# A change to a kernel

A Trainium2 kernel in Tile for eight cores. Each change is traced through the code before it is run; then its result is given, and at the end why.

## The inputs

From the reference program:

~~~python
kernel_name = 'mk_prb_d1_jaxref_r8_148c53'
~~~

The reference program's inputs, by name, type and shape, before any split over the cores:

~~~text
L0_attn_x: bfloat16 [8, 256, 256]
L0_attn_w_qkv: bfloat16 [768, 256]
L0_attn_b_qkv: bfloat16 [768]
L0_attn_w_o: bfloat16 [256, 256]
L0_attn_b_o: bfloat16 [256]
L0_ffn_gate_w: bfloat16 [64, 256]
L0_ffn_w_gate_up: bfloat16 [64, 352, 256]
L0_ffn_w_down: bfloat16 [64, 256, 176]
L0_ffn_ws_gate_up: bfloat16 [704, 256]
L0_ffn_ws_down: bfloat16 [256, 352]
~~~

## The kernel

This version passes the check below. Parts that the changes do not touch are left out, as marked.

~~~python
import concourse.bass as bass
from concourse import mybir
from concourse.libnrt import PhysicalAddress, get_dma_mask_from_physical, logical_to_physical_core_id
BF = mybir.dt.bfloat16
F32 = mybir.dt.float32
ALU = mybir.AluOpType
AF = mybir.ActivationFunctionType
ET = mybir.EngineType
GROUPS = [list(range(8))]
C = 48
NSL = 8 * C
BIG = 3.0e38
def input_shard_spec():
    ax = ("core_a", "core_b", "hbm")
    return {
        "L0_attn_x": (ax, None, None),
    }
def kernel(tc, ins, outs):
    Kern(tc, ins, outs[0]).run()
class Kern:
    def __init__(self, tc, ins, out):
        self.tc, self.nc, self.ins, self.out = tc, tc.nc, ins, out
    def f(self):
        return self.ps.tile([128, 512], F32, name="psb", tag="b")
    plan = ""
    def bank(self):
        w, self.plan = self.plan[:1] or "t", self.plan[1:]
        return w
    def b(self):
        w = self.bank()
        if w == "a":
            return self.accf.bitcast(BF)
        if w == "s":
            return self.ps.tile([128, 1024], BF, name="psh", tag="b")
        return self.pt.tile([128, 1024], BF, name="ptb", tag="t")
    def ft(self):
        w = self.bank()
        if w == "a":
            return self.accf
        if w == "s":
            return self.f()
        return self.pt.tile([128, 512], F32, name="ptf", tag="t")
    def warm(self, n):
        for _ in range(n):
            self.nc.tensor.matmul(self.accf, self.ones[:], self.wz[:], start=True, stop=True)
    def cp(self, eng, o, i):
        if eng is self.nc.scalar:
            eng.copy(o, i)
        else:
            eng.tensor_copy(o, i)
    def tile(self, shape, dt, name):
        return self.sb.tile(shape, dt, name=name)
    def loads(self):
        nc, ins, tile = self.nc, self.ins, self.tile
        S, A = nc.sync, nc.scalar
        self.x = tile([128, 2, 256], BF, "x")
        S.dma_start(out=self.x[:], in_=ins["L0_attn_x"].rearrange("o (t p) f -> p (o t) f", p=128))
        self.gw = tile([64, 256], BF, "gw")
        S.dma_start(out=self.gw[:], in_=ins["L0_ffn_gate_w"][:, :])
        self.wqkv = tile([128, 6, 256], BF, "wqkv")
        wq = ins["L0_attn_w_qkv"].rearrange("(t p) f -> p t f", p=128)
        S.dma_start(out=self.wqkv[:], in_=wq)
        bq = ins["L0_attn_b_qkv"]
        self.bqk16 = tile([128, 4], BF, "bqk16")
        self.wgu = ins["L0_ffn_w_gate_up"].rearrange("e (u r) f -> r e u f", u=2)
        self.wd = ins["L0_ffn_w_down"].rearrange("e (p i) f -> p e i f", i=2)
        self.wguA = tile([112, 8, 2, 256], BF, "wguA")
        self.wguB = tile([128, 8, 256], BF, "wguB")
        self.wdn = tile([128, 8, 2, 176], BF, "wdn")
        S.dma_start(out=self.bqk16[:], in_=bq[0:512].rearrange("(t p) -> p t", p=128))
        base = S.partition_id() * 8
        for ep in range(4):
            self.load_pair(base, ep)
            if ep == 0:
                self.bv = tile([128, 256], BF, "bv")
                self.load_slices(base)
                S.dma_start(out=self.bv[:], in_=bq[512:768].rearrange("(o f) -> o f", o=1).broadcast_to([128, 256]))
        self.bo = tile([128, 256], BF, "bo")
        S.dma_start(out=self.bo[:], in_=ins["L0_attn_b_o"].rearrange("(o f) -> o f", o=1).broadcast_to([128, 256]))
    def load_slices(self, base):
        ins, S = self.ins, self.nc.sync
        self.wss = self.tile([128, 864], BF, "wss")
        self.wsgs, self.wos, self.wsds = self.wss[0:88, 0:256], self.wss[0:32, 256:512], self.wss[0:32, 512:864]
        S.dma_start(out=self.wsgs, in_=ins["L0_ffn_ws_gate_up"][bass.ds(base * 11, 88)])
        S.dma_start(out=self.wos, in_=ins["L0_attn_w_o"][bass.ds(base * 4, 32)])
        S.dma_start(out=self.wsds, in_=ins["L0_ffn_ws_down"][bass.ds(base * 4, 32)])
    def load_pair(self, base, ep):
        S = self.nc.sync
        e2 = slice(2 * ep, 2 * ep + 2)
        src = bass.ds(base + 2 * ep, 2)
        for u in range(2):
            S.dma_start(out=self.wguA[:, e2, u], in_=self.wgu[0:112, src, u])
        for u in range(2):
            S.dma_start(out=self.wguB[64 * u:64 * u + 64, e2], in_=self.wgu[112:176, src, u])
        S.dma_start(out=self.wdn[:, e2], in_=self.wd[:, src])
    def consts(self):
        nc, tile = self.nc, self.tile
        P, V = nc.gpsimd, nc.vector
        self.ones = tile([128, 128], BF, "ones")
        V.memset(self.ones[:], 1.0)
        self.scre = tile([128, 2], F32, "scre")
        V.memset(self.scre[:], 0.0)
        self.nc.scalar.activation(self.scre[:], self.scre[:], AF.Exp)
        self.wz = tile([128, 512], BF, "wz")
        V.memset(self.wz[:], 0.0)
        self.mhalf = tile([128, 2], F32, "mhalf")
        V.memset(self.mhalf[:], -0.5)
        self.Lx = tile([128, 2, 66], F32, "Lx")
        V.memset(self.Lx[:, :, 64:66], BIG)
        self.vaug = tile([128, 2, 16, 17], BF, "vaug")
        V.memset(self.vaug[:, :, :, 16:17], 1.0)
        self.ident = tile([128, 128], BF, "ident")
        P.affine_select(out=self.ident[:], in_=self.ones[:], compare_op=ALU.is_equal, fill=0.0, base=0,
                        pattern=[[-1, 128]], channel_multiplier=1)
        self.pidx = tile([128, 2], mybir.dt.int32, "pidx")
        P.iota(self.pidx[:], pattern=[[16, 2]], base=0, channel_multiplier=1)
        self.cvi = tile([128, 2], mybir.dt.int32, "cvi")
        P.iota(self.cvi[:], pattern=[[128, 2]], base=0, channel_multiplier=1)
        self.tri = tile([128, 128], BF, "tri")
        P.affine_select(out=self.tri[:], in_=self.ones[:], compare_op=ALU.is_gt, fill=0.0, base=0,
                        pattern=[[1, 128]], channel_multiplier=-1)
        self.iota = tile([128, 32, 8], BF, "iota")
        P.iota(self.iota[:], pattern=[[1, 32], [0, 8]], base=-64, channel_multiplier=0,
               allow_small_or_imprecise_dtypes=True)
    def consts2(self):
        nc, tile = self.nc, self.tile
        P = nc.gpsimd
# ... lines 128 to 131 left out
        P.memset(self.cv[:], -64.0)
        self.at = tile([128, 2, 16, 16], BF, "at")
        P.memset(self.at[:], 0.0)
        self.a1 = [tile([128, C, 8], BF, "a1_%d" % i) for i in range(3)]
        for a1 in self.a1:
            P.memset(a1[0:64], 0.0)
    def parity(self):
        V, tile = self.nc.vector, self.tile
        pm = tile([128, 2], mybir.dt.int32, "pmi")
        V.tensor_scalar(pm[:], self.pidx[:], 16, None, ALU.bitwise_and)
        self.par = tile([128, 2], F32, "par")
        V.tensor_scalar(self.cvi[:], self.cvi[:], 3, None, ALU.arith_shift_right)
        self.cvf = tile([128, 2], F32, "cvf")
        V.tensor_copy(self.cvf[:], self.cvi[:])
        V.tensor_scalar(self.par[:], pm[:], 1.0 / 16.0, None, ALU.mult)
    def logits(self):
        nc, tile = self.nc, self.tile
        V, A, P, T = nc.vector, nc.scalar, nc.gpsimd, nc.tensor
        p1, p2 = self.b(), self.b()
# ... lines 151 to 171 left out
    def stats(self):
        nc, tile = self.nc, self.tile
        V, P = nc.vector, nc.gpsimd
        st6 = tile([128, 2, 6], F32, "st6")
        self.mv = mv = tile([128, 2, 2], F32, "mv")
        for t in range(2):
            V.bn_stats(st6[:, t], self.x[:, t])
        for t in range(2):
            V.bn_aggr(mv[:, t], st6[:, t])
    def stats_b(self):
        nc, tile, mv = self.nc, self.tile, self.mv
        V, P = nc.vector, nc.gpsimd
        var2 = tile([128, 2], F32, "var2")
        V.tensor_scalar(var2[:], mv[:, :, 1], 1e-5, None, ALU.add)
        self.nm = nm = tile([128, 2], F32, "nm")
        V.tensor_scalar(nm[:], mv[:, :, 0], -1.0, None, ALU.mult)
        self.rstd = rstd = tile([128, 2], F32, "rstd")
        P.tensor_tensor(rstd[:], var2[:], self.mhalf[:], ALU.pow)
    def topk(self):
        nc, tile = self.nc, self.tile
        V, A, pl, nm = nc.vector, nc.scalar, self.pl, self.nm
# ... lines 193 to 212 left out
    def positions(self):
        nc, tile = self.nc, self.tile
        V, T, M = nc.vector, nc.tensor, self.M
# ... lines 216 to 227 left out
        self.S = tile([128, 2, 8, 32, 8], BF, "S")
    def onehot(self, jp):
        js = slice(2 * jp, 2 * jp + 2)
        for t in range(2):
            self.nc.vector.tensor_tensor(self.S[:, t, js], self.posm[:, t, js].unsqueeze(2).broadcast_to([128, 2, 32, 8]),
                                         self.iota[:].unsqueeze(1).broadcast_to([128, 2, 32, 8]), ALU.is_equal)
    def overflow(self):
        V, tile = self.nc.vector, self.tile
        self.over = tile([128, 3, 64], F32, "over")
        V.tensor_tensor(self.over[:], self.pp[:, 128:320].rearrange("p (a b) -> p a b", a=3), self.thr[:], ALU.is_gt)
        self.ovft = tile([128, 1], F32, "ovft")
        self.ovf = self.ovft[:]
    def exps(self):
        A, tile = self.nc.scalar, self.tile
        self.E = tile([128, 2, 64], F32, "E")
        self.Z = tile([128, 2], F32, "Z")
        for t in range(2):
            A.activation(self.E[:, t], self.Lx[:, t, 0:64], AF.Exp, bias=self.nb[:, t:t + 1], scale=self.rstd[:, t:t + 1],
                         accum_out=self.Z[:, t:t + 1])
    def weights(self):
        V, tile = self.nc.vector, self.tile
        over = self.over
        sm = tile([128, 2], F32, "sm")
        self.EM = EM = tile([128, 2, 64], F32, "EM")
        for t in range(2):
            V.scalar_tensor_tensor(EM[:, t], self.E[:, t], 0.0, self.M[:, t], ALU.add, ALU.mult, accum_out=sm[:, t:t + 1])
        V.reduce_max(self.ovf, over[:].rearrange("p a b -> p (a b)"), axis=mybir.AxisListType.X)
        den = tile([128, 2], F32, "den")
        V.scalar_tensor_tensor(den[:], self.Z[:], 1e-20, sm[:], ALU.mult, ALU.add)
        self.rden = tile([128, 2], F32, "rden")
        ok = tile([128, 1], F32, "ok")
        V.tensor_scalar(ok[:], self.ovf, -1.0, 1.0, ALU.mult, ALU.add)
        V.reciprocal(self.rden[:], den[:])
        self.rok = tile([128, 2], F32, "rok")
        V.tensor_scalar(self.rok[:], self.rden[:], ok[:, 0:1], None, ALU.mult)
    def weights_b(self):
        V, tile, EM, rok = self.nc.vector, self.tile, self.EM, self.rok
        self.W = tile([128, 2, 8, 8], BF, "W")
        for t in range(2):
            V.tensor_scalar(self.W[:, t].rearrange("p j d -> p d j"), EM[:, t].rearrange("p (d j) -> p d j", d=8),
                            rok[:, t:t + 1], None, ALU.mult)
    def gather(self, jp, engs, units=(0, 1, 2, 3), warm=0, pool=None):
        T = self.nc.tensor
        for u in units:
            jj, h = u // 2, u % 2
            j = 2 * jp + jj
            pg = (pool or self.f)()
            if u == 0:
                self.warm(warm)
            for t in range(2):
                T.matmul(pg[:, t * 128:t * 128 + 256], self.xn[:, t, h * 128:h * 128 + 128],
                         self.S[:, t, j].rearrange("p c d -> p (c d)"), start=(t == 0), stop=(t == 1),
                         skip_group_check=True)
            self.cp(engs[u], self.xs[:, jp, :, h, jj, :].rearrange("p d c -> p c d"),
                    pg[:, 0:NSL].rearrange("p (c d) -> p c d", c=C))
    def send_x(self, jp):
        cc = self.cc
        inc = cc.remote_dma_broadcast_einops(
            self.xr[:, jp].rearrange("p r h j c -> p r (h j c)"), self.xs[:, jp].rearrange("p d h j c -> p d (h j c)"),
            remote_sem=cc.sems[jp], rearrange="R p S f -> S p R f")
        cc.wait_inc(cc.sems[jp], inc, acquire=[self.xr[:, jp]])
    def slots_by_row(self):
        T, V, S = self.nc.tensor, self.nc.vector, self.nc.sync
        p1 = self.b()
        for w, src in enumerate((self.posm, self.W)):
            T.transpose(p1[:, w * 128:w * 128 + 128], src[:].rearrange("p t j d -> p (t j d)"), self.ident[:])
        pw = self.tile([128, 2, 128], BF, "pw")
        V.tensor_copy(pw[:], p1[:, 0:256].rearrange("p (a b) -> p a b", a=2))
        scr = self.dr.tile([8, 16, 256], BF, name="scr")
        S.dma_start(out=scr[:].rearrange("d a f -> a d f"), in_=pw[:].rearrange("p w m -> p (w m)"))
        self.PW = [self.tile([128, 2, 2, 2, 128], BF, "PW%d" % i) for i in range(4)]
        for i in range(4):
            for t in range(2):
                S.dma_start(out=self.PW[i][:, t].rearrange("p j w m -> p (j w m)"),
                            in_=scr[:, 8 * t + 2 * i:8 * t + 2 * i + 2].rearrange("d a f -> d (a f)").unsqueeze(0).broadcast_to([16, 8, 512]))
    def comb(self, j, engs="VP"):
        E, M = (dict(V=self.nc.vector, P=self.nc.gpsimd)[e] for e in engs)
        ge = self.tile([128, 2, 2, 128], BF, "ge%d" % j)
        pw = self.PW[j // 2]
        E.tensor_tensor(ge[:], pw[:, :, j % 2, 0].unsqueeze(1).broadcast_to([128, 2, 2, 128]),
                        self.cv[:].rearrange("p k (t m) -> p k t m", t=2), ALU.is_equal)
        M.tensor_tensor(self.G[:, j], ge[:], pw[:, :, j % 2, 1].unsqueeze(1).broadcast_to([128, 2, 2, 128]), ALU.mult)
    def acc_of(self, t):
        return (self.acc[:, t].rearrange("p a b -> p (a b)"), self.acc2)[t == 1 and self.acc2 is not None]
    acc2 = None
    def scatter(self, j, ts=(0, 1), start=False):
        T = self.nc.tensor
        for t in ts:
            for k in range(2):
                T.matmul(self.acc_of(t), self.G[:, j, k, t], self.yr[:, j, t + k],
                         start=start and k == 0 and t == ts[0], stop=(j == 7 and k == 1), skip_group_check=True)
    def qkv_w(self, part):
        T, V = self.nc.tensor, self.nc.vector
        if part == 0:
            self.wqkT = self.tile([128, 2, 512], BF, "wqkT")
            self.wvT = self.tile([128, 2, 256], BF, "wvT")
# ... lines 324 to 336 left out
    def xn_t(self):
        T, V = self.nc.tensor, self.nc.vector
        p1 = self.b()
        for h in range(2):
            for t in range(2):
                T.transpose(p1[:, h * 256 + t * 128:h * 256 + t * 128 + 128], self.xn[:, t, h * 128:h * 128 + 128],
                            self.ident[:])
        self.xnT = self.tile([128, 2, 256], BF, "xnT")
        self.nc.scalar.copy(self.xnT[:], p1[:, 0:512].rearrange("p (a b) -> p a b", a=2))
    def qk_prep(self):
        P = self.nc.gpsimd
        self.bqk = self.tile([128, 4], F32, "bqk")
        P.tensor_copy(self.bqk[:], self.bqk16[:])
        self.bqm = self.tile([128, 2, 2], F32, "bqm")
        for par in range(2):
            P.tensor_scalar(self.bqm[:, par], self.bqk[:, 0:2], self.par[:, 1 - par:2 - par], None, ALU.mult)
        self.qT = self.tile([128, 2, 2, 256], BF, "qT")
        self.kT = self.tile([128, 2, 256], BF, "kT")
    def qk(self, g, engs):
        T, A, V = self.nc.tensor, self.nc.scalar, self.nc.vector
        pq = self.f()
        for w in range(2):
            c0 = w * 256 + g * 128
            for h in range(2):
                T.matmul(pq[:, w * 256:w * 256 + 256], self.wqkT[:, h, c0:c0 + 128], self.xnT[:, h],
                         start=(h == 0), stop=(h == 1))
        if engs[0] is A:
            A.activation(self.kT[:, g], pq[:, 256:512], AF.Identity, bias=self.bqk[:, 2 + g:3 + g])
        else:
            V.tensor_scalar(self.kT[:, g], pq[:, 256:512], self.bqk[:, 2 + g:3 + g], None, ALU.add)
        for par in range(2):
            if engs[1 + par] is A:
                A.activation(self.qT[:, par, g], pq[:, 0:256], AF.Identity, bias=self.bqm[:, par, g:g + 1],
                             scale=self.par[:, 1 - par:2 - par])
            else:
                V.tensor_scalar(self.qT[:, par, g], pq[:, 0:256], self.bqk[:, g:g + 1], self.par[:, 1 - par:2 - par],
                                ALU.add, ALU.mult)
    def vproj(self, pool=None):
        T, V = self.nc.tensor, self.nc.vector
        for t in range(2):
            pv = (pool or self.f)()
            for h in range(2):
                T.matmul(pv[:, 0:256], self.xnT[:, h, t * 128:t * 128 + 128], self.wvT[:, h], start=(h == 0), stop=(h == 1))
            V.tensor_tensor(self.vaug[:, t, :, 0:16], pv[:, 0:256].rearrange("p (g d) -> p g d", d=16),
                            self.bv[:].rearrange("p (g d) -> p g d", d=16), ALU.add)
    def scores(self, g, par):
        T, A = self.nc.tensor, self.nc.scalar
        if g == 0 and par == 0:
            self.probs = self.tile([128, 16, 2, 256], BF, "probs")
        sps = [self.f() for _ in range(4)]
        for k in range(2):
            for i in range(4):
                r = slice(32 * i, 32 * i + 32)
                T.matmul(sps[i][:, k * 256:k * 256 + 256], self.kT[r, g, k * 128:k * 128 + 128], self.qT[r, par, g, :],
                         start=True, stop=True)
        for i in range(4):
            A.activation(self.probs[:, 8 * g + 2 * i + par].rearrange("p k q -> p (k q)"), sps[i][:], AF.Exp, scale=0.25)
    def pv(self, g, pool=None):
        T, V = self.nc.tensor, self.nc.vector
        if g == 0:
            self.good = self.tile([128, 2, 16], mybir.dt.int32, "good")
            self.ngood = self.tile([128, 2], F32, "ngood")
        po = (pool or self.f)()
        for q in range(2):
            for i in range(8):
                c0 = q * 136 + i * 17
                for k in range(2):
                    T.matmul(po[:, c0:c0 + 17], self.probs[:, 8 * g + i, k, q * 128:q * 128 + 128],
                             self.vaug[:, k, 8 * g + i], start=(k == 0), stop=(k == 1))
        pov = po[:, 0:272].rearrange("p (q g d) -> p q g d", q=2, d=17)
        z = pov[:, :, :, 16]
        good = self.good[:, :, 8 * g:8 * g + 8]
        lo = self.wk.tile([128, 2, 8], F32, name="lo")
        V.tensor_scalar(lo[:], z, 1e-30, None, ALU.is_ge)
        V.scalar_tensor_tensor(good, z, 1e30, lo[:], ALU.is_le, ALU.mult, accum_out=self.ngood[:, g:g + 1])
        rec = self.wk.tile([128, 2, 8], F32, name="rec")
        V.reciprocal(rec[:], z)
        atr = self.wk.tile([128, 2, 8, 16], BF, name="atr")
        V.tensor_tensor(atr[:], pov[:, :, :, 0:16], rec[:].unsqueeze(3).broadcast_to([128, 2, 8, 16]), ALU.mult)
        V.copy_predicated(self.at[:, :, 8 * g:8 * g + 8], good.unsqueeze(3).broadcast_to([128, 2, 8, 16]), atr[:])
    def flag_a(self):
        V = self.nc.vector
        self.fb8 = self.tile([128, 1], BF, "flagb")
        fs = self.tile([128, 1], F32, "flags")
        V.reduce_sum(fs[:], self.ngood[:], axis=mybir.AxisListType.X)
        V.scalar_tensor_tensor(self.fb8[:], fs[:], 32.0, self.ovf, ALU.is_lt, ALU.max)
    def flag_b(self):
        V, T = self.nc.vector, self.nc.tensor
        pf = self.f()
        T.matmul(pf[:, 0:1], self.ones[:], self.fb8[:], start=True, stop=True)
        self.fi = self.tile([128, 1], mybir.dt.int32, "flagi")
        V.tensor_scalar(self.fi[:], pf[:, 0:1], 1.0, None, ALU.min)
    def flag_c(self):
        self.reg = self.nc.values_load(self.fi[0:1, 0:1], min_val=0, max_val=1)
    def fallback(self):
        tc, nc = self.tc, self.nc
        T, V, A, S = nc.tensor, nc.vector, nc.scalar, nc.sync
        wk, tile = self.fb, self.tile
# ... lines 435 to 442 left out
        with tc.For_i(0, 2) as g:
            with tc.For_i(0, 8) as h:
                mc = wk.tile([128, 1], F32, name="fmc")
                V.tensor_copy(mc[:], hm[:, bass.ds(h, 1)])
                for q in range(2):
                    qh = wk.tile([128, 128], BF, name="fqh")
# ... lines 449 to 451 left out
                    mx = wk.tile([128, 1], F32, name="fmx")
                    V.reduce_max(mx[:], ss[:, 0:256], axis=mybir.AxisListType.X)
                    V.tensor_scalar(mx[:], mx[:], -0.25, None, ALU.mult)
                    pr = wk.tile([128, 256], BF, name="fpr")
# ... lines 456 to 459 left out
                    pT = wk.tile([128, 256], BF, name="fpT")
# ... lines 461 to 465 left out
                    rc = wk.tile([128, 1], F32, name="frc")
# ... lines 467 to 474 left out
        p1 = self.b()
# ... lines 476 to 491 left out
        with tc.For_i(0, 64) as e:
            wA = wk.tile([112, 2, 256], BF, name="fwA")
            wB = wk.tile([128, 256], BF, name="fwB")
            wD = wk.tile([128, 2, 176], BF, name="fwD")
# ... lines 496 to 499 left out
            gT = wk.tile([128, 2, 352], BF, name="fgT")
            dT = wk.tile([128, 2, 256], BF, name="fdT")
            self.w_trans(wA[:], wB[:], wD[:], gT[:].rearrange("p a b -> p (a b)"), dT[:].rearrange("p a b -> p (a b)"), V, V)
            wc = wk.tile([128, 2, 1], F32, name="fwc")
# ... lines 504 to 509 left out
            s0 = wk.tile([128, 256], BF, name="fs0")
            s1 = wk.tile([128, 256], BF, name="fs1")
            a0 = wk.tile([128, 256], BF, name="fa0")
            a1 = wk.tile([128, 256], BF, name="fa1")
# ... lines 514 to 524 left out
    NW = 336
    def slices_t(self, eng):
        T = self.nc.tensor
        P = self.nc.gpsimd
        P.memset(self.mine[96:128, 304:336], 0.0)
        p1 = self.b()
        for h in range(2):
            T.transpose(p1[:, h * 88:h * 88 + 88], self.wsgs[:, h * 128:h * 128 + 128], self.ident[0:88, 0:88])
        for k in range(2):
            T.transpose(p1[:, 176 + k * 32:208 + k * 32], self.wos[:, k * 128:k * 128 + 128], self.ident[0:32, 0:32])
        for m in range(3):
            n = 128 if m < 2 else 96
            T.transpose(p1[0:n, 240 + m * 32:272 + m * 32],
                        self.wsds[:, 128 * m:128 * m + n], self.ident[0:32, 0:32])
        self.cp(eng, self.mine[:, 0:176], p1[:, 0:176])
        self.cp(eng, self.mine[:, 176:304].rearrange("p (b i j) -> p b i j", i=2, j=16),
                p1[:, 176:304].rearrange("p (b j i) -> p b i j", i=2, j=16))
        self.cp(eng, self.mine[0:96, 304:336].rearrange("p (i j) -> p i j", i=2),
                p1[0:96, 304:336].rearrange("p (j i) -> p i j", i=2))
    def slices_send(self):
        cc = self.cc
        inc = cc.remote_dma_broadcast_einops(self.wsgT[:], self.mine[:, 0:176].rearrange("p (h c) -> p h c", h=2),
                                             remote_sem=cc.sems[14], repeat="R p h c -> S p h R c")
        inc += cc.remote_dma_broadcast_einops(self.wsh[:], self.mine[:, 176:336], remote_sem=cc.sems[14], repeat="R p f -> S p R f")
        cc.wait_inc(cc.sems[14], inc, acquire=[self.wsh[:], self.wsgT[:]])
    def cols(self, c0, n=128):
        return self.wsh[0:n, :, c0:c0 + 32].rearrange("p r (i j) -> p i r j", i=2)
    def at_t(self, eng):
        T = self.nc.tensor
        self.atT = self.tile([128, 2, 256], BF, "atT")
        p1 = self.b()
        for k in range(2):
            for q in range(2):
                T.transpose(p1[:, k * 256 + q * 128:k * 256 + q * 128 + 128],
                            self.at[:, q].rearrange("p g d -> p (g d)")[:, k * 128:k * 128 + 128], self.ident[:])
        self.cp(eng, self.atT[:], p1[:, 0:512].rearrange("p (a b) -> p a b", a=2))
    def attn_b(self, k):
        T = self.nc.tensor
        for t in range(2):
            T.matmul(self.acc[:, t].rearrange("p a b -> p (a b)"), self.atT[:, k, t * 128:t * 128 + 128], self.cols(32 * k),
                     start=False, stop=False, skip_group_check=True)
    def w_trans(self, wA, wB, wD, oG, oD, ea, eb, warm=0):
        T = self.nc.tensor
        p1 = self.b()
        self.warm(warm)
        for h in range(2):
            for u in range(2):
                T.transpose(p1[:, h * 352 + u * 112:h * 352 + u * 112 + 112], wA[:, u, h * 128:h * 128 + 128],
                            self.ident[0:112, 0:112])
            T.transpose(p1[:, h * 352 + 224:h * 352 + 352], wB[:, h * 128:h * 128 + 128], self.ident[:])
        self.cp(ea, oG, p1[:, 0:704])
        p1 = self.b()
        for k in range(2):
            for i in range(2):
                T.transpose(p1[:, k * 256 + i * 128:k * 256 + i * 128 + 128], wD[:, i, 48 * k:48 * k + 128], self.ident[:])
        self.cp(eb, oD, p1[:, 0:512])
    def exp_w(self, e, ea, eb, warm=0):
        self.w_trans(self.wguA[:, e], self.wguB[:, e], self.wdn[:, e], self.wguT[:, e].rearrange("p a b -> p (a b)"),
                     self.wdT[:, e].rearrange("p a b -> p (a b)"), ea, eb, warm)
    def shared(self, m):
        T, V, A = self.nc.tensor, self.nc.vector, self.nc.scalar
        if m == 0:
            self.acts = self.tile([128, 3, 256], BF, "acts")
        n = 128 if m < 2 else 96
        pm = self.f()
        for u in range(2):
            for h in range(2):
                c0 = u * 352 + m * 128
                T.matmul(pm[0:n, u * 256:u * 256 + 256], self.wsgT[:, h].rearrange("p r c -> p (r c)")[:, c0:c0 + n], self.xnT[:, h],
                         start=(h == 0), stop=(h == 1))
        sil = self.wk.tile([128, NSL], BF, name="sil")
        A.activation(sil[0:n, 0:256], pm[0:n, 0:256], AF.Silu)
        self.late = lambda: V.tensor_tensor(self.acts[0:n, m], sil[0:n, 0:256], pm[0:n, 256:512], ALU.mult)
    def shared_b(self, t):
        T, acts = self.nc.tensor, self.acts
        for m in range(3):
            n = 128 if m < 2 else 96
            T.matmul(self.acc_of(t), acts[0:n, m, t * 128:t * 128 + 128], self.cols(64 + 32 * m, n),
                     start=False, stop=False, skip_group_check=True)
    def expert(self, j, order=(0, 2, 1)):
        T, V, A = self.nc.tensor, self.nc.vector, self.nc.scalar
        jp, jj = j // 2, j % 2
        pgs = [self.f() for _ in range(3)]
        for m in order:
            c0, n = 112 * m, 112 if m < 2 else 128
            for h in range(2):
                T.matmul(pgs[m][0:n, 0:NSL], self.wguT[:, j, h, c0:c0 + n], self.xr[:, jp, :, h, jj, :],
                         start=(h == 0), stop=(h == 1))
        wk = self.wk
        s0 = wk.tile([128, NSL], BF, name="sil")
        s1 = wk.tile([128, NSL], BF, name="sil1")
        a0 = wk.tile([128, C, 8], BF, name="a0")
        a1 = self.a1[j % 3]
        A.activation(s0[0:112], pgs[0][0:112, 0:NSL], AF.Silu)
        A.activation(s1[64:128], pgs[2][0:64, 0:NSL], AF.Silu)
        return s0, s1, a0, a1, pgs
    def act(self, st):
        V = self.nc.vector
        s0, s1, a0, a1, pgs = st
        V.tensor_tensor(a0[0:112], s0[0:112].rearrange("p (r c) -> p c r", r=8),
                        pgs[1][0:112, 0:NSL].rearrange("p (r c) -> p c r", r=8), ALU.mult)
        V.tensor_tensor(a1[64:128], s1[64:128].rearrange("p (r c) -> p c r", r=8),
                        pgs[2][64:128, 0:NSL].rearrange("p (r c) -> p c r", r=8), ALU.mult)
        return a0, a1
    def down(self, j, a, engs=None, pool=None, mid=None):
        cc = self.cc
        T, V, A = self.nc.tensor, self.nc.vector, self.nc.scalar
        a0f = a[0][:].rearrange("p c r -> p (c r)")
        a1f = a[1][:].rearrange("p c r -> p (c r)")
        engs = engs or (A, V)
        for k0, n, eng in ((0, 2, engs[0]), (2, 1, engs[1])):
            if k0 and mid:
                mid()
            py = (pool or self.f)()
            for k in range(k0, k0 + n):
                o = py[:, (k - k0) * 256:(k - k0) * 256 + 256]
                T.matmul(o, a0f[0:112, k * 128:k * 128 + 128], self.wdT[0:112, j, 0], start=True, stop=False)
                T.matmul(o, a1f[:, k * 128:k * 128 + 128], self.wdT[:, j, 1], start=False, stop=True)
            self.cp(eng, self.ys[:, j, k0:k0 + n].rearrange("p a b -> p (a b)"), py[:, 0:n * 256])
        inc = cc.remote_dma_broadcast_einops(
            self.yr[:, j].rearrange("p k h -> p (k h)"), self.ys[:, j].rearrange("p k h -> p (k h)"),
            remote_sem=cc.sems[4 + j], rearrange="R (c S) f -> S (c R) f", sizes={"c": 16})
        cc.wait_inc(cc.sems[4 + j], inc, acquire=[self.yr[:, j]])
    def slot_ids(self):
        for k in range(2):
            self.nc.gpsimd.tensor_scalar(self.cv[:, k], self.cv[:, k], self.cvf[:, k:k + 1], None, ALU.add)
    def to_rank0(self, out, dst, src, sem):
        cc = self.cc
        for arm in self.tc.SwitchCoreId([ET.Pool, ET.SP]):
            me = arm.logical % 8
            chip = [logical_to_physical_core_id(arm.logical - me + r, arm.node_id_4) for r in range(8)]
            to = PhysicalAddress.from_phys(chip[0], node_id=arm.node_id_4)
            cc.remote_dma(dst[:, me], src, remote_sem=sem, pid=to.pnc, routing_id=to.rid,
                          dma_engine_mask=get_dma_mask_from_physical(chip[me], chip[0]))
            if me == 0:
                cc.wait_inc(sem, sum(get_dma_mask_from_physical(c, chip[0]).bit_count() for c in chip), acquire=[dst])
                self.nc.sync.dma_start(out=out, in_=dst)
    def extra_init(self):
        for t in range(2):
            self.nc.gpsimd.tensor_tensor(self.extra[:, t], self.x[:, t].rearrange("p (q i) -> p i q", i=2),
                                         self.bo[:].rearrange("p (q i) -> p i q", i=2), ALU.add)
    def run(self):
        from contextlib import ExitStack
        tc, nc, tile = self.tc, self.nc, self.tile
        V, A, P, T = nc.vector, nc.scalar, nc.gpsimd, nc.tensor
        PS = bass.MemoryType.PSUM
        order = {ET.PE, ET.DVE, ET.Activation, ET.Pool}
        with ExitStack() as st:
            self.sb = st.enter_context(tc.tile_pool(name="sb", bufs=1))
            self.wk = st.enter_context(tc.tile_pool(name="wk", bufs=3))
            self.fb = st.enter_context(tc.tile_pool(name="fb", bufs=1))
            self.dr = st.enter_context(tc.tile_pool(name="dr", bufs=1, space=bass.MemoryType.DRAM))
            self.pt = st.enter_context(tc.tile_pool(name="pt", bufs=2, space=PS))
            self.xs = tile([128, 4, 8, 2, 2, C], BF, "xs")
            self.xr = tile([128, 4, 8, 2, 2, C], BF, "xr")
            self.ys = tile([128, 8, 3, 256], BF, "ys")
            self.yr = tile([128, 8, 3, 256], BF, "yr")
            fin = [tile([128, 256], BF, "fin%d" % t) for t in range(2)]
            every = [tile([128, 8, 256], BF, "every%d" % t) for t in range(2)]
            self.wguT = tile([128, 8, 2, 352], BF, "wguT")
            self.wdT = tile([128, 8, 2, 256], BF, "wdT")
            self.mine = tile([128, self.NW], BF, "mine")
            self.wsgT = tile([128, 2, 8, 88], BF, "wsgT")
            self.wsh = tile([128, 8, 160], BF, "wsh")
            self.G = tile([128, 8, 2, 2, 128], BF, "G")
            self.extra = tile([128, 2, 2, 128], F32, "extra")
            self.cc = cc = st.enter_context(tc.collective(
                replica_groups=GROUPS, sems=15, shared_outs=[self.xr[:], self.yr[:], self.wsh[:], self.wsgT[:], every[0][:], every[1][:]]))
            self.ps = st.enter_context(tc.tile_pool(name="ps", bufs=5, space=PS))
            self.pa = st.enter_context(tc.tile_pool(name="pa", bufs=1, space=PS))
            self.acc = self.pa.tile([128, 2, 2, 128], F32, name="acc")
            self.accf = self.acc[:].rearrange("p a b c -> p (a b c)")
            with tc.manual_schedule(engines=order):
# ... lines 698 to 700 left out
                self.stats()
                self.warm(4)
                self.logits()
                self.topk()
                self.qk_prep()
                self.qkv_w(0)
                self.plan = "a" "t"
                self.qkv_w(1)
                self.consts2()
# ... lines 710 to 720 left out
                self.send_x(1)
                A.activation(self.scre[:], self.scre[:], AF.Silu)
                self.exp_w(1, V, V)
                self.qk(0, (V, V, V))
                e0 = self.expert(0)
                self.onehot(2)
                a0 = self.act(e0)
                e1 = self.expert(1)
                self.plan = "a"
                self.slices_t(A)
                self.slices_send()
                self.exp_w(2, V, V)
                self.qk(1, (A, A, A))
                a1 = self.act(e1)
                self.down(0, a0)
                self.vproj(self.ft)
                self.gather(2, (V, A, V, A))
                self.send_x(2)
                e2 = self.expert(2)
                self.onehot(3)
                a2 = self.act(e2)
                self.down(1, a1)
                self.exp_w(3, V, A)
                self.gather(3, (V, A, V, A))
                self.send_x(3)
                e3 = self.expert(3)
                self.plan = "ta" "tt" "a" "tt" "at" "ta" "t" "ta"
                self.weights()
                a3 = self.act(e3)
                self.down(2, a2, (V, V), self.ft)
                self.scores(0, 0)
                self.weights_b()
                self.exp_w(4, V, V)
                self.slots_by_row()
                self.scores(0, 1)
                self.exp_w(5, V, V)
                self.slot_ids()
                self.extra_init()
                self.down(3, a3, (V, V), self.ft)
                self.scores(1, 0)
                self.exp_w(6, V, V)
                self.pv(0, self.ft)
                self.scores(1, 1)
                self.exp_w(7, V, V)
                self.comb(0, "VV")
                e4 = self.expert(4, (0, 1, 2))
                self.comb(1, "VV")
                self.comb(2)
                a4 = self.act(e4)
                self.pv(1, self.ft)
                self.scatter(0, (0, 1), True)
                e5 = self.expert(5, (0, 1, 2))
                self.scatter(1, (0,))
                self.down(4, a4, None, self.ft, lambda: self.scatter(1, (1,)))
                a5 = self.act(e5)
                e6 = self.expert(6, (0, 1, 2))
                self.at_t(V)
                self.comb(3)
                self.flag_a()
                self.down(5, a5, None, self.ft)
                self.attn_b(0)
                self.attn_b(1)
                self.comb(4)
                a6 = self.act(e6)
                e7 = self.expert(7, (0, 1, 2))
                self.scatter(2)
                a7 = self.act(e7)
                self.flag_b()
                self.comb(5)
                self.down(6, a6, None, self.ft)
                self.shared(0)
                self.comb(6, "VV")
                self.down(7, a7, (A, A), self.ft)
                self.scatter(3, (1,))
                self.late()
                V.tensor_tensor(self.extra[:, 1], self.acc[:, 1], self.extra[:, 1], ALU.add)
                self.shared(1)
                self.comb(7)
                self.late()
                self.shared(2)
                self.late()
                self.flag_c()
                for j in (3, 4, 5, 6):
                    self.scatter(j, (0,))
                self.shared_b(0)
                self.scatter(7, (0,))
                self.acc2 = self.ft()[:, 0:256]
                for j in (4, 5, 6, 7):
                    self.scatter(j, (1,), start=(j == 4))
                self.shared_b(1)
                self.plan = "s" * 64
                with tc.If(self.reg > 0):
                    self.fallback()
                o = self.out.rearrange("b (t p) f -> t p b f", p=128)
                for t in range(2):
                    a = (self.acc[:, 0], self.acc2.rearrange("p (a b) -> p a b", a=2))[t]
                    V.tensor_tensor(fin[t][:].rearrange("p (q i) -> p i q", i=2), a, self.extra[:, t], ALU.add)
                    self.to_rank0(o[t], every[t][:], fin[t][:], cc.sems[12 + t])
~~~

## The check

Each version is built for the chip and then run in the instruction-level simulator with its race detector on. The run must end, and the outputs must be finite and agree with the reference within bounds. A version can fail by a data race, a semaphore race, a deadlock, NaN or inf, wrong values, a read of memory that it has not written, or a refusal by the build. The simulator fills memory that was never written with NaN and refuses most reads of bytes that still belong to an earlier tile. Tile gives a tile its slot at its first write; tiles of one tag take their slots in the order in which the code first writes them, while other ready work may be reordered; a deadlock over slots is found when the kernel is built. The race detector takes semaphore waits and drains, with what follows from them, as order. Queue order serves between TensorE's matmuls and transposes, except in the row-tile case below; on another engine it does not order a compute instruction's write after an earlier compute instruction's read, whatever the distance. It also counts as data races, when nothing orders them, two engines on one PSUM bank and 32-partition quadrant, reads included; two matmuls from different row tiles of one tiling mode into one bank and quadrant; and two Pool instructions in which different Q7 cores both read or both write the same 16 partitions, the cores being counted from each operand's start partition. A wait on an engine's compute instruction covers its earlier compute instructions. Most reads of SBUF or PSUM bytes last written under another tensor's name are refused, padding included.

## Change 1, to the kernel above

~~~diff
--- before.py
+++ after.py
@@ -86,13 +86,15 @@
         S.dma_start(out=self.wsds, in_=ins["L0_ffn_ws_down"][bass.ds(base * 4, 32)])
     def load_pair(self, base, ep):
         S = self.nc.sync
-        e2 = slice(2 * ep, 2 * ep + 2)
-        src = bass.ds(base + 2 * ep, 2)
-        for u in range(2):
-            S.dma_start(out=self.wguA[:, e2, u], in_=self.wgu[0:112, src, u])
-        for u in range(2):
-            S.dma_start(out=self.wguB[64 * u:64 * u + 64, e2], in_=self.wgu[112:176, src, u])
-        S.dma_start(out=self.wdn[:, e2], in_=self.wd[:, src])
+        for e in (2 * ep, 2 * ep + 1):
+            odd = e % 2
+            src = bass.ds(base + e, 1)
+            S.dma_start(out=self.wguA[:, e], in_=self.wgu[64 * odd:64 * odd + 112, src].rearrange("r o u f -> r (o u) f"))
+            for u in range(2):
+                p0 = 64 * (u ^ odd)
+                S.dma_start(out=self.wguB[p0:p0 + 64, e:e + 1], in_=self.wgu[112 * (1 - odd):112 * (1 - odd) + 64, src, u])
+            if not odd:
+                S.dma_start(out=self.wdn[:, e:e + 2], in_=self.wd[:, bass.ds(base + e, 2)])
     def consts(self):
         nc, tile = self.nc, self.tile
         P, V = nc.gpsimd, nc.vector
@@ -132,9 +134,6 @@
         P.memset(self.cv[:], -64.0)
         self.at = tile([128, 2, 16, 16], BF, "at")
         P.memset(self.at[:], 0.0)
-        self.a1 = [tile([128, C, 8], BF, "a1_%d" % i) for i in range(3)]
-        for a1 in self.a1:
-            P.memset(a1[0:64], 0.0)
     def parity(self):
         V, tile = self.nc.vector, self.tile
         pm = tile([128, 2], mybir.dt.int32, "pmi")
@@ -544,9 +543,9 @@
     def slices_send(self):
         cc = self.cc
         inc = cc.remote_dma_broadcast_einops(self.wsgT[:], self.mine[:, 0:176].rearrange("p (h c) -> p h c", h=2),
-                                             remote_sem=cc.sems[14], repeat="R p h c -> S p h R c")
-        inc += cc.remote_dma_broadcast_einops(self.wsh[:], self.mine[:, 176:336], remote_sem=cc.sems[14], repeat="R p f -> S p R f")
-        cc.wait_inc(cc.sems[14], inc, acquire=[self.wsh[:], self.wsgT[:]])
+                                             remote_sem=cc.sems[8], repeat="R p h c -> S p h R c")
+        inc += cc.remote_dma_broadcast_einops(self.wsh[:], self.mine[:, 176:336], remote_sem=cc.sems[8], repeat="R p f -> S p R f")
+        cc.wait_inc(cc.sems[8], inc, acquire=[self.wsh[:], self.wsgT[:]])
     def cols(self, c0, n=128):
         return self.wsh[0:n, :, c0:c0 + 32].rearrange("p r (i j) -> p i r j", i=2)
     def at_t(self, eng):
@@ -563,7 +562,7 @@
         for t in range(2):
             T.matmul(self.acc[:, t].rearrange("p a b -> p (a b)"), self.atT[:, k, t * 128:t * 128 + 128], self.cols(32 * k),
                      start=False, stop=False, skip_group_check=True)
-    def w_trans(self, wA, wB, wD, oG, oD, ea, eb, warm=0):
+    def w_trans(self, wA, wB, wD, oG, oD, ea, eb, warm=0, odd=0):
         T = self.nc.tensor
         p1 = self.b()
         self.warm(warm)
@@ -576,11 +575,13 @@
         p1 = self.b()
         for k in range(2):
             for i in range(2):
-                T.transpose(p1[:, k * 256 + i * 128:k * 256 + i * 128 + 128], wD[:, i, 48 * k:48 * k + 128], self.ident[:])
-        self.cp(eb, oD, p1[:, 0:512])
+                c0, n = ((48 * k, 128), (64 - 64 * k, 112))[odd]
+                T.transpose(p1[0:n, k * 256 + i * 128:k * 256 + i * 128 + 128], wD[:, i, c0:c0 + n], self.ident[:])
+        n = 112 if odd else 128
+        self.cp(eb, oD[0:n], p1[0:n, 0:512])
     def exp_w(self, e, ea, eb, warm=0):
         self.w_trans(self.wguA[:, e], self.wguB[:, e], self.wdn[:, e], self.wguT[:, e].rearrange("p a b -> p (a b)"),
-                     self.wdT[:, e].rearrange("p a b -> p (a b)"), ea, eb, warm)
+                     self.wdT[:, e].rearrange("p a b -> p (a b)"), ea, eb, warm, e % 2)
     def shared(self, m):
         T, V, A = self.nc.tensor, self.nc.vector, self.nc.scalar
         if m == 0:
@@ -614,37 +615,36 @@
         s0 = wk.tile([128, NSL], BF, name="sil")
         s1 = wk.tile([128, NSL], BF, name="sil1")
         a0 = wk.tile([128, C, 8], BF, name="a0")
-        a1 = self.a1[j % 3]
+        a1 = wk.tile([128, C, 8], BF, name="a1")
         A.activation(s0[0:112], pgs[0][0:112, 0:NSL], AF.Silu)
-        A.activation(s1[64:128], pgs[2][0:64, 0:NSL], AF.Silu)
-        return s0, s1, a0, a1, pgs
+        g, u = ((0, 64), (64, 0))[j % 2]
+        A.activation(s1[u:u + 64], pgs[2][g:g + 64, 0:NSL], AF.Silu)
+        return s0, s1, a0, a1, pgs, slice(u, u + 64)
     def act(self, st):
         V = self.nc.vector
-        s0, s1, a0, a1, pgs = st
+        s0, s1, a0, a1, pgs, r = st
         V.tensor_tensor(a0[0:112], s0[0:112].rearrange("p (r c) -> p c r", r=8),
                         pgs[1][0:112, 0:NSL].rearrange("p (r c) -> p c r", r=8), ALU.mult)
-        V.tensor_tensor(a1[64:128], s1[64:128].rearrange("p (r c) -> p c r", r=8),
-                        pgs[2][64:128, 0:NSL].rearrange("p (r c) -> p c r", r=8), ALU.mult)
-        return a0, a1
-    def down(self, j, a, engs=None, pool=None, mid=None):
-        cc = self.cc
-        T, V, A = self.nc.tensor, self.nc.vector, self.nc.scalar
-        a0f = a[0][:].rearrange("p c r -> p (c r)")
-        a1f = a[1][:].rearrange("p c r -> p (c r)")
-        engs = engs or (A, V)
-        for k0, n, eng in ((0, 2, engs[0]), (2, 1, engs[1])):
-            if k0 and mid:
-                mid()
-            py = (pool or self.f)()
-            for k in range(k0, k0 + n):
-                o = py[:, (k - k0) * 256:(k - k0) * 256 + 256]
-                T.matmul(o, a0f[0:112, k * 128:k * 128 + 128], self.wdT[0:112, j, 0], start=True, stop=False)
-                T.matmul(o, a1f[:, k * 128:k * 128 + 128], self.wdT[:, j, 1], start=False, stop=True)
-            self.cp(eng, self.ys[:, j, k0:k0 + n].rearrange("p a b -> p (a b)"), py[:, 0:n * 256])
+        V.tensor_tensor(a1[r], s1[r].rearrange("p (r c) -> p c r", r=8),
+                        pgs[2][r, 0:NSL].rearrange("p (r c) -> p c r", r=8), ALU.mult)
+        return a0, a1, r
+    def down(self, j, acts, engs, pool=None):
+        cc, T = self.cc, self.nc.tensor
+        X, Z, Y = [(pool or self.f)() for _ in range(3)]
+        for pair in (((0, 0, X, 0), (1, 2, Z, 1)), ((0, 1, X, 1), (1, 0, Y, 0)), ((0, 2, Z, 0), (1, 1, Y, 1))):
+            for part in range(2):
+                for w, k, bank, c in pair:
+                    r = (slice(0, 112), acts[w][2])[part]
+                    T.matmul(bank[:, c * 256:c * 256 + 256], acts[w][part][r].rearrange("p c r -> p (c r)")[:, k * 128:k * 128 + 128],
+                             self.wdT[r, j + w, part], start=(part == 0), stop=(part == 1))
+        self.cp(engs[0], self.ys[:, j, 0:2].rearrange("p a b -> p (a b)"), X[:, 0:512])
+        self.cp(engs[2], self.ys[:, j:j + 2, 2], Z[:, 0:512].rearrange("p (a b) -> p a b", a=2))
+        self.cp(engs[1], self.ys[:, j + 1, 0:2].rearrange("p a b -> p (a b)"), Y[:, 0:512])
+        sem = cc.sems[4 + j // 2]
         inc = cc.remote_dma_broadcast_einops(
-            self.yr[:, j].rearrange("p k h -> p (k h)"), self.ys[:, j].rearrange("p k h -> p (k h)"),
-            remote_sem=cc.sems[4 + j], rearrange="R (c S) f -> S (c R) f", sizes={"c": 16})
-        cc.wait_inc(cc.sems[4 + j], inc, acquire=[self.yr[:, j]])
+            self.yr[:, j:j + 2].rearrange("p j k h -> p (j k h)"), self.ys[:, j:j + 2].rearrange("p j k h -> p (j k h)"),
+            remote_sem=sem, rearrange="R (c S) f -> S (c R) f", sizes={"c": 16})
+        cc.wait_inc(sem, inc, acquire=[self.yr[:, j:j + 2]])
     def slot_ids(self):
         for k in range(2):
             self.nc.gpsimd.tensor_scalar(self.cv[:, k], self.cv[:, k], self.cvf[:, k:k + 1], None, ALU.add)
@@ -689,7 +689,7 @@
             self.G = tile([128, 8, 2, 2, 128], BF, "G")
             self.extra = tile([128, 2, 2, 128], F32, "extra")
             self.cc = cc = st.enter_context(tc.collective(
-                replica_groups=GROUPS, sems=15, shared_outs=[self.xr[:], self.yr[:], self.wsh[:], self.wsgT[:], every[0][:], every[1][:]]))
+                replica_groups=GROUPS, sems=11, shared_outs=[self.xr[:], self.yr[:], self.wsh[:], self.wsgT[:], every[0][:], every[1][:]]))
             self.ps = st.enter_context(tc.tile_pool(name="ps", bufs=5, space=PS))
             self.pa = st.enter_context(tc.tile_pool(name="pa", bufs=1, space=PS))
             self.acc = self.pa.tile([128, 2, 2, 128], F32, name="acc")
@@ -732,31 +732,30 @@
                 self.exp_w(2, V, V)
                 self.qk(1, (A, A, A))
                 a1 = self.act(e1)
-                self.down(0, a0)
                 self.vproj(self.ft)
                 self.gather(2, (V, A, V, A))
                 self.send_x(2)
+                self.plan = "att"
+                self.down(0, (a0, a1), (A, V, V), self.ft)
                 e2 = self.expert(2)
                 self.onehot(3)
                 a2 = self.act(e2)
-                self.down(1, a1)
                 self.exp_w(3, V, A)
                 self.gather(3, (V, A, V, A))
                 self.send_x(3)
                 e3 = self.expert(3)
-                self.plan = "ta" "tt" "a" "tt" "at" "ta" "t" "ta"
+                self.plan = "tt" "a" "tt" "att" "ta" "t" "ta" "t"
                 self.weights()
                 a3 = self.act(e3)
-                self.down(2, a2, (V, V), self.ft)
+                self.exp_w(4, V, V)
                 self.scores(0, 0)
                 self.weights_b()
-                self.exp_w(4, V, V)
                 self.slots_by_row()
+                self.exp_w(5, V, V)
                 self.scores(0, 1)
-                self.exp_w(5, V, V)
                 self.slot_ids()
                 self.extra_init()
-                self.down(3, a3, (V, V), self.ft)
+                self.down(2, (a2, a3), (V, V, V), self.ft)
                 self.scores(1, 0)
                 self.exp_w(6, V, V)
                 self.pv(0, self.ft)
@@ -770,43 +769,46 @@
                 self.pv(1, self.ft)
                 self.scatter(0, (0, 1), True)
                 e5 = self.expert(5, (0, 1, 2))
-                self.scatter(1, (0,))
-                self.down(4, a4, None, self.ft, lambda: self.scatter(1, (1,)))
+                self.scatter(1)
+                e6 = self.expert(6, (0, 1, 2))
                 a5 = self.act(e5)
-                e6 = self.expert(6, (0, 1, 2))
                 self.at_t(V)
+                self.scatter(2)
                 self.comb(3)
                 self.flag_a()
-                self.down(5, a5, None, self.ft)
+                self.plan = "tst"
+                self.down(4, (a4, a5), (A, A, V), self.ft)
                 self.attn_b(0)
                 self.attn_b(1)
                 self.comb(4)
                 a6 = self.act(e6)
                 e7 = self.expert(7, (0, 1, 2))
-                self.scatter(2)
+                self.comb(5)
+                self.comb(7)
+                self.flag_b()
+                self.shared(0)
                 a7 = self.act(e7)
-                self.flag_b()
-                self.comb(5)
-                self.down(6, a6, None, self.ft)
-                self.shared(0)
-                self.comb(6, "VV")
-                self.down(7, a7, (A, A), self.ft)
                 self.scatter(3, (1,))
                 self.late()
+                self.comb(6, "VV")
                 V.tensor_tensor(self.extra[:, 1], self.acc[:, 1], self.extra[:, 1], ALU.add)
                 self.shared(1)
-                self.comb(7)
                 self.late()
+                self.plan = "tst"
+                self.down(6, (a6, a7), (A, V, A), self.ft)
                 self.shared(2)
                 self.late()
                 self.flag_c()
-                for j in (3, 4, 5, 6):
+                for j in (3, 4, 5):
                     self.scatter(j, (0,))
                 self.shared_b(0)
-                self.scatter(7, (0,))
                 self.acc2 = self.ft()[:, 0:256]
-                for j in (4, 5, 6, 7):
+                for j in (4, 5):
                     self.scatter(j, (1,), start=(j == 4))
+                for j in (6, 7):
+                    self.scatter(j, (0,))
+                for j in (6, 7):
+                    self.scatter(j, (1,))
                 self.shared_b(1)
                 self.plan = "s" * 64
                 with tc.If(self.reg > 0):
@@ -815,4 +817,4 @@
                 for t in range(2):
                     a = (self.acc[:, 0], self.acc2.rearrange("p (a b) -> p a b", a=2))[t]
                     V.tensor_tensor(fin[t][:].rearrange("p (q i) -> p i q", i=2), a, self.extra[:, t], ALU.add)
-                    self.to_rank0(o[t], every[t][:], fin[t][:], cc.sems[12 + t])
+                    self.to_rank0(o[t], every[t][:], fin[t][:], cc.sems[9 + t])
~~~

### Trace

1. Hunks in order.
- `load_pair`: seven sync DMAs per pair instead of five; odd experts take gate/up rows 64:176 in `wguA` and rows 0:64 in `wguB` with the halves swapped.
- `consts2`: the three zero-padded `a1_*` tiles go.
- `slices_send`: semaphore 14 becomes 8.
- `w_trans`, `exp_w`: new `odd`; odd down weights fill partitions 0:112.
- `expert`, `act`: `a1` is a `wk` tile (3 slots), and only 64 partitions of it are written.
- `down`: two experts, three banks X, Z, Y, semaphore 4 + j//2.
- `run`: 11 semaphores, new plans, new order of down/scatter/comb/shared; final semaphores 9 and 10.

2. Loads. `wgu` has strides e: 352*256, u: 176*256. For e=0 the rows are 0:112 and 112:176, with p0 = 0, 64. For e=1 they are 64:176, and `112 * (1 - odd)` = 0 gives 0:64, gate at p0=64 and up at p0=0. Each side of the `wguA` DMA is [112,2,256]; (o u) merges since o has size 1 and its stride is also 2*176*256. `wguB` is [64,1,256] on both sides. `wdn[:, e:e+2]` is loaded at the even expert. For e=7 the source is base+7, in range.

3. Odd arithmetic, followed to the end. Columns 0:112 and 112:224 of `wguT` hold gate and up rows 64:176, so `a0` row r is f=64+r. Column block 224:352 gives PSUM partitions 0:64 = up rows 0:64 and 64:128 = gate rows 0:64. With `g, u` = (64, 0), silu reads `pgs[2][64:128]` into `s1[0:64]`, and `a1[0:64]` multiplies `pgs[2][0:64]`. In `w_trans`, (64, 112) at k=0 puts f=64..175 on rows 0..111, and (0, 112) at k=1 puts f=0..111 there. `down` pairs rows 0:112 with part 0 and rows 0:64 with part 1: f=64..175 and 0..63, each once. Even experts keep f=0..111 and, through 48+64, f=112..175 on rows 64:128. The values agree.

4. Is anything unwritten read now that the zeros are gone? `acts[w][part][r]` takes `a1` at exactly the rows `act` wrote, and `wdT[r, j + w, part]` at 0:112, 64:128 or 0:64. Odd `wdT` rows 112:128 are neither written nor read, and the copy takes only `p1[0:n, 0:512]`, all of it transposed into. The call printed in `fallback` leaves `odd` at 0, hence n=128. Part of `fallback` and of `consts2` is left out; the printed lines show no other use of `self.a1`.

5. Can row tiles collide in `down`? Part 1 has K=64: w=0 sits on rows 64:128, w=1 on rows 0:64. Adjacent part-1 matmuls go to X/Z, X/Y and Z/Y, always two banks. X receives only row tile 64, Y only 0. Z receives row tile 0 in the first pair (c=1) and row tile 64 in the third (c=0). Between those two stand the part-0 matmuls with K=112, which occupy the full row range; one of them writes Z c=0 itself. A full-row matmul is not in the two-row-tile mode, and queue order places it after the first and before the second. The Trainium skill's PSUM page forbids different row tiles in one bank at the same time; the full-row instructions keep them apart in time, so this one closes, though it is the tightest spot.

6. Start bits. On the PSUM page `first_mm` clears the bits of the whole bank and leaves the data. X: c0 is finished (start, stop) before c1 starts. Z: c1 is finished in pair 1, c0 starts in pair 3. Y: c0 in pair 2, c1 in pair 3. No open group is cleared. The copies map Z columns 0 and 1 to `ys[:, j, 2]` and `ys[:, j+1, 2]`, matching (0,2,Z,0) and (1,2,Z,1).

7. Plans. `"att"` at `down(0)`: X is `accf`, Z and Y the two `pt` slots, first written in the order X, Z, Y as allocated. The long plan has 14 letters: exp_w(4) tt, slots_by_row a, exp_w(5) tt, down(2) att, exp_w(6) ta, pv(0) t, exp_w(7) ta, pv(1) t. That is 14 used, none left over. After `scatter(0, (0, 1), True)` no "a" is drawn: `at_t` defaults to t, and the later plans are `"tst"` twice and then `"s" * 64`. Thus `acc` is not overwritten while accumulating.

8. Do five `ps` slots suffice when `e6` precedes `act(e5)`? Three plus three is six. But `pgs[0]` of e5 has one reader, the Silu on ScalarE, issued before e6; `act` reads only `pgs[1]` and `pgs[2]`. With order (0, 1, 2), e6 takes slots 3, 4 and then slot 0 after that Silu. No later instruction is needed, so there is no cycle. For `down(4)`, Z comes after `act(e5)`: at most 3+1. Around e7: 3, `flag_b` 1, `shared(0)` 1, making 5 even without early release.

9. `wk` slots: `a1` lives from `act` to `down`. a0, a1, a2 take three; a3 follows `down(0)`. a4, a5 free at `down(4)`, before a7 needs the fourth turn. `sil` holds at most e5 and e6, or e7 and one shared tile. The bytes equal the removed three tiles of 768.

10. Semaphores: 0–3 x, 4–7 down for j=0, 2, 4, 6, 8 slices, 9–10 output; 11 in all, none shared between streams. Each `yr[:, j:j+2]` is acquired before its scatter: 0, 1 after down(0); 2, 3 after down(2); 4, 5 after down(4); 6, 7 after down(6).

11. Accumulation coverage. t=0: 0, 1, 2, then 3, 4, 5, shared, 6, 7. t=1: 0, 1, 2, attention, 3 in `acc`, read into `extra`; then 4, 5, 6, 7 and shared in `acc2`, started at j=4. `comb(7)` and `comb(6)` both precede use. `acc2` takes a `pt` slot once the X or Y copy of `down(6)` is done. Each `late()` precedes the next `shared`, and all three precede `shared_b(0)`.

12. Forecast: no fault survives. The riskiest new access is the pair of row tiles meeting in Z, closed by the `part` 0 matmuls of `slice(0, 112)` issued between them; next is the sixth `ps` tile, closed by the Silu that alone reads `pgs[0]`. The version is expected to pass.

Verdict before the run: it passes the check (chance of passing: 82 in 100).

### Result

The version failed with a data race.

~~~text
concourse.bass_interp.WorkerRaceCondition: Worker process crashed during simulation: 1 (exit code 1), 2 (exit code 1), 3 (exit code 1), 4 (exit code 1), 5 (exit code 1), 6 (exit code 1), 7 (exit code 1), 8 (exit code 1)
Worker 1 raised bass_rust.PsumBankConflict: PSUM bank conflict (core 0): PE WRITE(ptf_500) and the earlier PE WRITE(ptf_500) both use PSUM bank 0, partitions 0-31, and nothing orders them: the earlier instruction is PE instruction #252 and engine PE is only synchronized with PE instructions through #228. PSUM collision: two Tensor Engine matmuls from different row tiles (stationary operands at SBUF partitions 0 and 64, tiling mode 64x128) write the same PSUM bank quadrant (partitions 0-127 and 0-127) without ordering. The PE array runs different row tiles of one tiling mode concurrently; on tr [cut]
Prior Instruction I-505 :  PE Matmult out=[dt.float32@ptf_500_set+256:[[512, 128], [1, 256]]] in=[dt.bfloat16@wdT_117_set+768:[[4096, 64], [1, 256]], dt.bfloat16@a1_433_set+256:[[384, 64], [1, 128]]] start_tensor_calc=False stop_tensor_calc=True tile_size=(64, 128) tile_position=(0, 0) ldweights=False  layer=timed_kernel
Current Instruction I-512 :  PE Matmult out=[dt.float32@ptf_500_set:[[512, 128], [1, 256]]] in=[dt.bfloat16@wdT_117_set+262400:[[4096, 64], [1, 256]], dt.bfloat16@a1_414_set+24832:[[384, 64], [1, 128]]] start_tensor_calc=False stop_tensor_calc=True tile_size=(64, 128) tile_position=(64, 0) ldweights=False  update:S[PE_88]+=4 layer=timed_kernel
Prior Instruction Traceback:
File "kernel.py", line 19, in kernel
Kern(tc, ins, outs[0]).run()
File "kernel.py", line 739, in run
self.down(0, (a0, a1), (A, V, V), self.ft)
File "kernel.py", line 638, in down
T.matmul(bank[:, c * 256:c * 256 + 256], acts[w][part][r].rearrange("p c r -> p (c r)")[:, 
~~~

## Trying a fix

Both writes go to `Z` (`ptf_500`) in `down(0, ...)`. The prior one, I-505, PE instruction #252, writes column 256 from `wdT` offset 768: expert 1, part 1, row tile 0. The current I-512 writes column 0 from offset 262400, partition 64 plus 256: expert 0, part 1, row tile 64. PE is synchronized only through #228. The new pairing lets the third pair return to Z, and step 5 wrongly takes the intervening full-row matmuls as order; queue order does not serve between these two row tiles of one tiling mode in one bank. The message is cut after "on tr". A wait or an explicit drain between the two would serve, or separate banks for the halves. Copying Z's second half right after the first pair supplies the wait without a fourth bank. X and Y each meet one row tile; every `down` call shares the cure.

~~~diff
--- before.py
+++ after.py
@@ -632,5 +632,5 @@
         cc, T = self.cc, self.nc.tensor
         X, Z, Y = [(pool or self.f)() for _ in range(3)]
-        for pair in (((0, 0, X, 0), (1, 2, Z, 1)), ((0, 1, X, 1), (1, 0, Y, 0)), ((0, 2, Z, 0), (1, 1, Y, 1))):
+        for n, pair in enumerate((((0, 0, X, 0), (1, 2, Z, 1)), ((0, 1, X, 1), (1, 0, Y, 0)), ((0, 2, Z, 0), (1, 1, Y, 1)))):
             for part in range(2):
                 for w, k, bank, c in pair:
@@ -638,6 +638,8 @@
                     T.matmul(bank[:, c * 256:c * 256 + 256], acts[w][part][r].rearrange("p c r -> p (c r)")[:, k * 128:k * 128 + 128],
                              self.wdT[r, j + w, part], start=(part == 0), stop=(part == 1))
+            if n == 0:
+                self.cp(engs[2], self.ys[:, j + 1, 2], Z[:, 256:512])
         self.cp(engs[0], self.ys[:, j, 0:2].rearrange("p a b -> p (a b)"), X[:, 0:512])
-        self.cp(engs[2], self.ys[:, j:j + 2, 2], Z[:, 0:512].rearrange("p (a b) -> p a b", a=2))
+        self.cp(engs[2], self.ys[:, j, 2], Z[:, 0:256])
         self.cp(engs[1], self.ys[:, j + 1, 0:2].rearrange("p a b -> p (a b)"), Y[:, 0:512])
         sem = cc.sems[4 + j // 2]
~~~

The early copy waits for I-505, and Tile keeps a PE write behind another engine's read of the same bank, so the third pair's first Z write waits for that copy and, through it, for row tile 0. Tile counts, slots, plans and semaphores stay the same; each `down` gains one copy, which depends on no later instruction. The rest is a fault hidden by this first stop, such as one in a left-out line. Chance of passing: 85 in 100.

The patched version passed the check.

The run confirms that a wait between the two Z writes removes the race. The patch cures the fault: the third pair's writes to Z now follow the copy of Z's other half, and with it the first pair. It gives up the single two-column copy of Z, and the third pair's Z matmuls now wait for the early copy. The patched version was not run on a chip. The printed code shows no other place to mend.

## Why change 1 failed

The deciding rule stands in the check: queue order serves between TensorE's matmuls and transposes except between two matmuls from different row tiles of one tiling mode into one bank and quadrant. Only a wait or a drain orders those, and the K=112 matmuls in between are neither. Before the change `down` used 112 rows, or all 128 of the zero-padded `a1`, so no 64-row tile arose there.

The Trainium skill's PSUM page calls writes from different row tiles to one bank and quadrant at the same time a collision. Whether the K=112 matmuls keep these two apart on a chip was not run.

The trace in hindsight. Step 5 reached the right bank and both row tiles, then closed it wrongly: "the full-row instructions keep them apart in time". It assumed that a matmul of another tiling mode, placed between by queue order, counts as ordering. In the failing version no engine reads Z until both writes are issued, so nothing there waits on the first. The step's "not in the two-row-tile mode" fits the part-0 matmuls but says nothing about the two part-1 writes. Its remark that adjacent matmuls use two banks is correct and beside the point, since distance does not help. Step 12 repeated the closing as the line of defence. The patched version leaves the pairing as it was and adds the missing wait. A smaller omission: step 11's list for t=0 leaves out attention, though `attn_b` adds to both halves of `acc`.

To carry over. When matmuls that use only some of the array's rows are packed into shared PSUM banks, list the row tiles that write each bank and quadrant. Two different row tiles of one tiling mode need a wait or a drain between their writes that covers the earlier one; without it they fail this check, even with full-height matmuls queued between them.
